# Per-batch adapter-selected linear map with four-stream residual mixing of tokens

A Trainium2 kernel in raw Bass, and a series of changes to it. Each change is traced through the code, then its result is given.

For each of eight batches the Sync queue loads a selected weight set unit by unit together with the tokens. The Scalar engine rounds each piece into a high part, and the Vector engine subtracts to get the low part. The Tensor engine accumulates three products per chunk into the banks `acc[t]`, over four passes of eight units. The Scalar engine copies each finished pass into `cond`. The result is then transposed through `turn_ps` and projected to logits, and those logits weigh the residual mixing of the previous batch through the four slots of `piece`. Counting semaphores order everything between queues, and a last section for the final batch shares the work among all engines.

## The inputs

The reference program's inputs, by name, type and shape:

~~~text
x: float32 [8, 512, 2048]
itok_B_3_7: int32 [8]
L0_cond_weight: float32 [8, 2048, 2048]
L0_ffn_W_res: float32 [16, 2048]
L0_ffn_W_pre: float32 [4, 2048]
L0_ffn_W_post: float32 [4, 2048]
L0_ffn_H_res_base: float32 [4, 4]
L0_ffn_H_pre_base: float32 [4]
L0_ffn_H_post_base: float32 [4]
L0_ffn_gate: float32 [1]
L0_ffn_W_branch: float32 [512, 512]
~~~

## The kernel

This version passes the check below. Parts that the changes do not touch are left out, as marked.

~~~python
from contextlib import ExitStack
import numpy as np
import concourse.bass as bass
from concourse import mybir
F32 = mybir.dt.float32
F32R = mybir.dt.float32r
I32 = mybir.dt.int32
ACT = mybir.ActivationFunctionType
ALU = mybir.AluOpType
AX = mybir.AxisListType.X
P = 128
BATCHES, TOKENS, DIM = 8, 512, 2048
ADAPTERS = 8
STREAMS = 4
C = DIM // STREAMS
TILES = TOKENS // P
CHUNKS = DIM // P
UNIT_CHUNKS = 2
PASS_UNITS = CHUNKS // UNIT_CHUNKS
UNITS = STREAMS * PASS_UNITS
LO_SLOTS = 4
HI_SLOTS = 4
AHEAD = 2
NRES = STREAMS * STREAMS
NLOGIT = NRES + 2 * STREAMS
GATE = NLOGIT
MIX_PAIRS = TILES * 2
OUT_SLOTS = 4
RMS_EPS = 1.1920929e-07
TAU = 0.1
BLOCKS = 2
FAST = 24
FIRST_X = 3
CONSTANTS_AT = 6
WARM_UP = 40
TURN_AT = {True: (0, 1, 2, 3), False: (1, 5, 8, 11)}
PROJECT_AT = {True: (1, 2, 3, 4), False: (4, 8, 11, 15)}
SPLIT_AT = {True: (0, 0, 1, 1), False: (1, 3, 4, 6)}
GATHER_AT = 5
RMS_AT = 0
STATS_AT = 3
BLOCK_AT = (3, 12)
FAST_AT = ((5, 12), (13, 20))
FINAL_AT = 20
PRE_AT = (8, 12, 16, 24)
PRE_T_AT = (10, 14, 23, 26)
PRE_SPLIT_AT = (11, 15, 24, 27)
Y_AT = (13, 17, 25, 28)
MIX_AT = (21, 22, 24, 25, 26, 27, 29, 30)
RESIDUAL_AT = (14, 15, 16, 17, 24, 25, 26, 27)
STORE_AT = (23, 24, 26, 27, 28, 29, 31, 31)
DVE_STEPS = 404 + BLOCKS * FAST * 6
ASKS, DONES = 9, 10
END_VECTOR = (((0, 0), (0, 1)), ((1, 0), (1, 1)), ((2, 0), (2, 1)), ((3, 0),))
END_TENSOR = ((0, 2), (1, 2), (2, 2), (3, 1), (3, 2))
END_GPSIMD_TERMS = TILES * STREAMS - 2
ROWMAX, LOG, SUM, COLMAX, A, B, INV = range(7)
def build(nc, xt, xn, wt, ids, wall, base, wb, out):
    ctx = ExitStack()
    with ctx:
        def sb(name, shape, dt=F32):
            return ctx.enter_context(nc.sbuf_tensor(name, shape, dt))
        def ps(name, shape):
            return ctx.enter_context(nc.psum_tensor(name, shape, F32))
        def sem(name):
            return ctx.enter_context(nc.semaphore(name))
# ... lines 67 to 80 left out
        wall_sb = sb("wall_sb", [P, CHUNKS, 2 * NLOGIT], F32R)
        wb_sb = sb("wb_sb", [P, 2, C // P, C], F32R)
        wall_raw = cond[:, 1, 0, :, :].rearrange("p t c -> p (t c)")[:, 0:CHUNKS * NLOGIT]
        wall_raw = wall_raw.rearrange("p (k l) -> p k l", l=NLOGIT)
        wb_raw = cond[:, 1, 1, :, :]
        ident = sb("ident", [P, P])
        pair_sum = sb("pair_sum", [2 * NLOGIT, NLOGIT])
        base_sb = sb("base_sb", [P, NLOGIT + 1])
        logit = sb("logit", [P, TILES, NLOGIT])
        kern = sb("kern", [P, TILES * NRES])
        work = sb("work", [P, TILES * NRES])
        vec = sb("vec", [P, 7, TILES * STREAMS])
        ssq = sb("ssq", [P, TILES, STREAMS])
# ... lines 94 to 103 left out
        w_in = [sem(f"w_in{i}") for i in range(LO_SLOTS)]
        x_in = [sem(f"x_in{i}") for i in range(PASS_UNITS)]
        base_in, wall_in, wb_in = sem("base_in"), sem("wall_in"), sem("wb_in")
        const_hi, const_ready = sem("const_hi"), sem("const_ready")
        ident_zero, ident_ready = sem("ident_zero"), sem("ident_ready")
        w_hi_ready = sem("w_hi_ready")
        w_lo_ready = sem("w_lo_ready")
        x_hi_ready, x_lo_ready = sem("x_hi_ready"), sem("x_lo_ready")
        unit_done = sem("unit_done")
        acc_done = sem("acc_done")
        cond_ready = sem("cond_ready")
        acc_free = sem("acc_free")
        turn_done = sem("turn_done")
        cond_hi_ready, cond_lo_ready = sem("cond_hi_ready"), sem("cond_lo_ready")
        project_done = sem("project_done")
        logit_copied, logit_gathered = sem("logit_copied"), sem("logit_gathered")
        stats_read = sem("stats_read")
        act_ask, act_done = sem("act_ask"), sem("act_done")
        gate_exp, gate_ready = sem("gate_exp"), sem("gate_ready")
        pre_ready, pre_turned = sem("pre_ready"), sem("pre_turned")
        pre_hi_ready, pre_lo_ready = sem("pre_hi_ready"), sem("pre_lo_ready")
        y_ready = sem("y_ready")
# ... lines 126 to 134 left out
        block = ctx.enter_context(nc.Block())
        def wait_unit(eng, b, unit):
            n, u = divmod(unit, PASS_UNITS)
            if isinstance(b, int) and b * UNITS + unit < 0:
# ... lines 139 to 141 left out
            else:
                eng.wait_ge(acc_done, (b * STREAMS + n + 1) * TILES)
        def turned_jobs(plan, n, at):
            return [k for k, when in enumerate(plan[n == 0]) if when == at]
        def batches(eng, body, ending):
            for b in range(BATCHES):
                body(b, b % 2, b > 0)
            ending()
        @block.sync
        def _(sp):
            def index(value):
                return value if isinstance(value, int) else sp.snap(value)
            def adapter_of(b):
                return sp.value_load(ids[0:1, bass.ds(b, 1)], min_val=0, max_val=ADAPTERS - 1)
            def load_weights(adapter, b, unit):
                slot = unit % LO_SLOTS
                place = index(adapter * UNITS + unit % UNITS)
                wait_unit(sp, b, unit - LO_SLOTS)
                sp.dma_start(w_raw[:, slot, :, :],
                             wt[bass.ds(place, 1), :, :]
                             .rearrange("a p (k c) -> (a p) k c", k=UNIT_CHUNKS)
                             ).then_inc(w_in[slot], 16)
            def load_x(b, u, pieces_of=None):
                place = index(b * PASS_UNITS + u)
                if pieces_of is not None:
                    count = index(pieces_of * 2 * 16)
                wait_unit(sp, b - 1, 3 * PASS_UNITS + u)
                if pieces_of is not None:
                    for slot in range(OUT_SLOTS):
                        sp.wait_ge(stored[slot], count)
                sp.dma_start(x_raw[:, 2 * u:2 * u + 2, :],
                             xt[bass.ds(place, 1), :, :]
                             .rearrange("a p (k s) -> (a p) k s", k=UNIT_CHUNKS)
                             ).then_inc(x_in[u], 16)
            def load_last_residual(q):
                wait_unit(sp, BATCHES - 1, 3 * PASS_UNITS + q)
                sp.dma_start(end_out[:, 2 * q:2 * q + 2, :], rows(xn, (BATCHES - 1) * MIX_PAIRS + q)
                             ).then_inc(x_in[q], 16)
            def ending():
                load_last_residual(MIX_PAIRS - 1)
                for q in range(MIX_PAIRS):
                    t, p = divmod(q, 2)
                    streams = [(t, 2 * p), (t, 2 * p + 1)]
                    for n, group in enumerate(END_VECTOR):
                        if group[0] in streams:
                            sp.wait_ge(mixed, 1 + (BATCHES - 1) * MIX_PAIRS + n + 1)
                    for n, stream in enumerate(END_TENSOR):
                        if stream in streams:
                            sp.wait_ge(summed_copied, n + 1)
                    if q == MIX_PAIRS - 1:
                        sp.wait_ge(mixed, 1 + (BATCHES - 1) * MIX_PAIRS + len(END_VECTOR) + 1)
                    elif p == 1:
                        sp.wait_ge(terms_added, (t + 1) * STREAMS)
                    sp.dma_start(rows(out, (BATCHES - 1) * MIX_PAIRS + q),
                                 end_out[:, 2 * q:2 * q + 2, :]).then_inc(stored[q % OUT_SLOTS], 16)
            def rows(t, place):
                return t[bass.ds(place, 1), :, :].rearrange("a p (s c) -> (a p) s c", s=2)
            def body(b, parity, end):
                last = isinstance(b, int) and b == BATCHES - 1
                adapter = adapter_of(b)
                if not end:
                    for u in range(PASS_UNITS):
                        load_x(b, u)
                        if u < AHEAD + 2:
                            load_weights(adapter, b, u)
                        if u == 0:
                            sp.dma_start(base_sb[:], base.to_broadcast([P, NLOGIT + 1])
                                         ).then_inc(base_in, 16)
                    sp.dma_start(wall_raw, wall).then_inc(wall_in, 16)
                    sp.dma_start(wb_raw, wb).then_inc(wb_in, 16)
                else:
                    load_x(b, PASS_UNITS - 1)
                for U in range(UNITS):
                    unit = U + AHEAD + 1
                    if unit < UNITS and (end or U > 0):
                        load_weights(adapter, b, unit)
                    if not last:
                        if unit == UNITS - 1:
                            following = adapter_of(b + 1)
                        if unit >= UNITS:
                            load_weights(following, b, unit)
                    for q in range(MIX_PAIRS):
                        slot, use = q % OUT_SLOTS, q // OUT_SLOTS
                        if end and U == STORE_AT[q]:
                            place = index((b - 1) * MIX_PAIRS + q)
                            sp.wait_ge(mixed, 1 + (b - 1) * MIX_PAIRS + q + 1)
                            sp.dma_start(rows(out, place), piece[:, slot, :, :]
                                         ).then_inc(stored[slot], 16)
                        if end and U == RESIDUAL_AT[q]:
                            place = index((b - 1) * MIX_PAIRS + q)
                            if use > 0:
                                sp.wait_ge(stored[slot], ((b - 1) * 2 + 1) * 16)
                            sp.dma_start(piece[:, slot, :, :], rows(xn, place)
                                         ).then_inc(residual_in[slot], 16)
                    if not last and U > 3 * PASS_UNITS:
                        load_x(b + 1, U - 3 * PASS_UNITS - 1,
                               pieces_of=b if end and U == UNITS - 1 else None)
                    if last and U > 3 * PASS_UNITS:
                        load_last_residual(U - 3 * PASS_UNITS - 1)
            batches(sp, body, ending)
            for slot in range(OUT_SLOTS):
                sp.wait_ge(stored[slot], BATCHES * 2 * 16)
        @block.gpsimd
        def _(pool):
            nc.gpsimd.memset(ident[:], 0.0).then_inc(ident_zero, 1)
            pool.wait_ge(ident_zero, 1)
            nc.gpsimd.affine_select(out=ident[:], in_=ident[:], compare_op=ALU.not_equal,
                                    fill=1.0, base=0, pattern=[[-1, P]],
                                    channel_multiplier=1).then_inc(ident_ready, 1)
            def ending():
                first_tile = (BATCHES - 1) * TILES
                def pre_low(t):
                    pool.wait_ge(pre_hi_ready, first_tile + t + 1)
                    pool.wait_ge(pre_copied, t + 1)
                    nc.gpsimd.tensor_tensor(xpre_t[:, 1, :], xpre[:],
                                            xpre_t[:, 0, :].bitcast(F32), ALU.subtract
                                            ).then_inc(pre_lo_ready, 1)
                def add_y(t):
                    for i in range(STREAMS):
                        plane = t * STREAMS + i
                        pool.wait_ge(x_in[plane // 2], (BATCHES + 1) * 16)
                        pool.wait_ge(y_weighed, plane + 1)
                        nc.gpsimd.tensor_tensor(end_out[:, plane, :], end_out[:, plane, :],
                                                end_term[:, i, t, :], ALU.add
                                                ).then_inc(base_added, 1)
                def mix_stream(t):
                    plane = (t + 1) * STREAMS - 1
                    pool.wait_ge(base_added, plane + 1)
                    for j in range(min(STREAMS, END_GPSIMD_TERMS - t * STREAMS)):
                        pool.wait_ge(terms_ready, t * STREAMS + j + 1)
                        if j > 0:
                            pool.wait_ge(terms_added, t * STREAMS + j)
                        nc.gpsimd.tensor_tensor(end_out[:, plane, :], end_out[:, plane, :],
                                                end_term[:, j, t, :], ALU.add
                                                ).then_inc(terms_added, 1)
                pre_low(0)
                for t in range(TILES):
                    if t + 1 < TILES:
                        pre_low(t + 1)
                    add_y(t)
                for t in range(TILES):
                    mix_stream(t)
            ending()
        @block.scalar
        def _(act):
            nc.scalar.preload_act_table_set("natural_log_exp_and_others")
            def w_high(b, unit):
                act.wait_ge(w_in[unit % LO_SLOTS],
                            (b * (UNITS // LO_SLOTS) + unit // LO_SLOTS + 1) * 16)
                wait_unit(act, b, unit - HI_SLOTS)
                nc.scalar.activation(w_hi[:, unit % HI_SLOTS, :, :],
                                     w_raw[:, unit % LO_SLOTS, :, :], ACT.Copy
                                     ).then_inc(w_hi_ready, 1)
            def x_high(b, u):
                act.wait_ge(x_in[u], (b + 1) * 16)
                ks = slice(2 * u, 2 * u + 2)
                nc.scalar.activation(x_hi[:, ks, :], x_raw[:, ks, :], ACT.Copy
                                     ).then_inc(x_hi_ready, 1)
            def evacuate(b, parity, n, t):
                done = (b * STREAMS + n) * TILES + t + 1
                act.wait_ge(acc_done, done)
                if n == 0 and t == 0 and not (isinstance(b, int) and b == 0):
                    act.wait_ge(stats_read, b)
                if n == 0 and not (isinstance(b, int) and b < 2):
                    act.wait_ge(mixed, 1 + (b - 1) * MIX_PAIRS)
                nc.scalar.activation(cond[:, parity, n, t, :], acc[t][:], ACT.Copy
                                     ).then_inc(cond_ready, 1)
                act.wait_ge(cond_ready, done)
                nc.scalar.activation(acc[t][:], acc[t][:], ACT.Square,
                                     accum_out=ssq[:, t, n:n + 1]).then_inc(acc_free, 1)
            def tile_of_previous_pass(b, parity, n, t):
                if n > 0:
                    evacuate(b, parity, n - 1, t)
                else:
                    evacuate(b - 1, 1 - parity, STREAMS - 1, t)
            def ending():
                b, c = BATCHES, BATCHES - 1
                first_tile, job = c * TILES, (BATCHES * STREAMS - 1) * TILES
                asks, dones = c * ASKS, c * DONES
                def weigh(o, i, weight, signal):
                    nc.scalar.activation(o, i, ACT.Copy, scale=weight).then_inc(signal, 1)
                def split_pre(t):
                    act.wait_ge(pre_turned, first_tile + t + 1)
# ... lines 325 to 332 left out
                def weigh_streams(t):
                    for j in range(STREAMS):
                        weigh(end_term[:, j, t, :], end_c[:, j, t, :],
                              logit[:, t, NRES + j:NRES + j + 1], pre_weighed)
# ... lines 337 to 341 left out
                def mix_weight(t, i, j):
                    return kern[:, t * NRES + i * STREAMS + j:][:, 0:1]
                def diagonal(n, j):
                    t, i = END_TENSOR[n]
                    weigh(end_diagonal[:, n, j * P:(j + 1) * P], ident[:],
                          mix_weight(t, i, j), diagonal_ready)
# ... lines 348 to 360 left out
                for k in range(C // P):
                    act.wait_ge(turn_done, job + k + 1)
                    if k == 1:
                        act.wait_ge(y_ready, first_tile)
                    else:
                        act.wait_ge(project_done, job + max(0, k - 1))
                    nc.scalar.activation((cond_t, xpre_t)[k % 2][:, 0, :],
                                         (turn_ps, y_ps[0])[k % 2][:], ACT.Copy
                                         ).then_inc(cond_hi_ready, 1)
                    if k == 1:
                        act.wait_ge(cond_ready, job + TILES)
                        nc.scalar.activation(acc[TILES - 1][:], acc[TILES - 1][:], ACT.Square,
                                             accum_out=ssq[:, TILES - 1, STREAMS - 1:STREAMS]
# ... lines 374 to 377 left out
                answer_log_step(asks, 0)
                act.wait_ge(mixed, 1 + c * MIX_PAIRS)
                weigh_streams(0)
                for t in range(TILES):
# ... lines 382 to 396 left out
                copy_sum(len(END_TENSOR) - 1)
            def split_turned(job):
                act.wait_ge(turn_done, job + 1)
                if not (isinstance(job, int) and job == 0):
                    act.wait_ge(project_done, job)
                nc.scalar.activation(cond_t[:, 0, :], turn_ps[:], ACT.Copy
                                     ).then_inc(cond_hi_ready, 1)
            def answer(asked, o, i, func, scale=1.0):
                act.wait_ge(act_ask, asked)
                nc.scalar.activation(o, i, func, scale=scale).then_inc(act_done, 1)
            def copy_logits(b):
                act.wait_ge(project_done, b * STREAMS * TILES)
                nc.scalar.activation(xpre[0:2 * NLOGIT, :], logit_ps[0:2 * NLOGIT, :],
                                     ACT.Copy).then_inc(logit_copied, 1)
            def answer_rms(asks, dones):
                answer(asks + 1, vec[:, 1, 0:TILES], vec[:, 0, 0:TILES], ACT.Ln)
                act.wait_ge(act_done, dones + 1)
                nc.scalar.activation(vec[:, 2, 0:TILES], vec[:, 1, 0:TILES], ACT.Exp,
                                     scale=-0.5).then_inc(act_done, 1)
            def answer_softmaxes(asks):
                heads = logit[:, :, NRES:NLOGIT]
                answer(asks + 2, heads, heads, ACT.Exp)
# ... lines 419 to 426 left out
            def body(b, parity, end):
                last = isinstance(b, int) and b == BATCHES - 1
                if not end:
                    for u in range(FIRST_X):
                        x_high(b, u)
                        if u < AHEAD:
                            w_high(b, u)
                asks, dones = (b - 1) * ASKS, (b - 1) * DONES
                for U in range(UNITS):
                    n, u = divmod(U, PASS_UNITS)
                    if u == 0 and (n > 0 or end):
                        tile_of_previous_pass(b, parity, n, TILES - 1)
                    if U + AHEAD < UNITS:
                        w_high(b, U + AHEAD)
                    elif not last:
                        w_high(b + 1, U + AHEAD - UNITS)
                    for k in turned_jobs(SPLIT_AT, n, u):
                        if n > 0 or end:
                            split_turned((b * STREAMS + n - 1) * TILES + k)
                    if end and U == RMS_AT:
                        answer_rms(asks, dones)
                    if end and U == STATS_AT - 1:
                        copy_logits(b)
                    if end and U < 2:
                        x_high(b, PASS_UNITS - 2 + U)
                    if not last and U >= 3 * PASS_UNITS + 2:
                        x_high(b + 1, U - 3 * PASS_UNITS - 2)
                    if not end and U + AHEAD in range(FIRST_X, PASS_UNITS):
                        x_high(b, U + AHEAD)
                    if not end and U == CONSTANTS_AT:
                        act.wait_ge(wall_in, 16)
                        nc.scalar.activation(wall_sb[:, :, 0:NLOGIT], wall_raw, ACT.Copy
                                             ).then_inc(const_hi, 1)
                        act.wait_ge(wb_in, 16)
                        nc.scalar.activation(wb_sb[:, 0, :, :], wb_raw, ACT.Copy
                                             ).then_inc(const_hi, 1)
                        act.wait_ge(base_in, 16)
                        nc.scalar.activation(gate[:, 0:1], base_sb[:, GATE:GATE + 1], ACT.Exp,
                                             scale=-1.0).then_inc(gate_exp, 1)
                    if end and U == STATS_AT:
                        answer_softmaxes(asks)
                    if end and U in BLOCK_AT:
                        answer_log_step(asks, BLOCK_AT.index(U))
                    for t in range(TILES):
                        if end and U == PRE_SPLIT_AT[t]:
                            act.wait_ge(pre_turned, (b - 1) * TILES + t + 1)
                            if t > 0:
                                act.wait_ge(y_ready, (b - 1) * TILES + t)
                            nc.scalar.activation(xpre_t[:, 0, :], y_ps[t % 2][:], ACT.Copy
                                                 ).then_inc(pre_hi_ready, 1)
                    if u == PASS_UNITS - 1:
                        for t in range(TILES - 1):
                            evacuate(b, parity, n, t)
            batches(act, body, ending)
        @block.vector
        def _(dve):
            def w_low(b, unit):
                dve.wait_ge(w_hi_ready, b * UNITS + unit + 1)
                lo, hi = unit % LO_SLOTS, unit % HI_SLOTS
                nc.vector.tensor_tensor(w_lo[:, lo, :, :], w_raw[:, lo, :, :],
                                        w_hi[:, hi, :, :].bitcast(F32), ALU.subtract
                                        ).then_inc(w_lo_ready, 1)
            def x_low(b, u):
                dve.wait_ge(x_hi_ready, b * PASS_UNITS + u + 1)
                ks = slice(2 * u, 2 * u + 2)
                nc.vector.tensor_tensor(x_lo[:, ks, :], x_raw[:, ks, :],
                                        x_hi[:, ks, :].bitcast(F32), ALU.subtract
                                        ).then_inc(x_lo_ready, 1)
            def constants():
                dve.wait_ge(const_hi, 2)
                nc.vector.tensor_tensor(wall_sb[:, :, NLOGIT:2 * NLOGIT], wall_raw,
                                        wall_sb[:, :, 0:NLOGIT].bitcast(F32), ALU.subtract
                                        ).then_inc(const_ready, 1)
                nc.vector.tensor_tensor(wb_sb[:, 1, :, :], wb_raw,
                                        wb_sb[:, 0, :, :].bitcast(F32), ALU.subtract
                                        ).then_inc(const_ready, 1)
                dve.wait_ge(ident_ready, 1)
                nc.vector.tensor_tensor(pair_sum[:], ident[0:2 * NLOGIT, 0:NLOGIT],
                                        ident[0:2 * NLOGIT, NLOGIT:2 * NLOGIT], ALU.add
                                        ).then_inc(const_ready, 1)
                dve.wait_ge(gate_exp, 1)
                nc.vector.tensor_scalar(gate[:, 1:2], gate[:, 0:1], 1.0, None, ALU.add
                                        ).then_inc(gate_ready, 1)
                dve.wait_ge(gate_ready, 1)
                nc.vector.reciprocal(gate[:, 1:2], gate[:, 1:2]).then_inc(gate_ready, 1)
                dve.wait_ge(gate_ready, 2)
                nc.vector.tensor_scalar(gate[:, 2:3], gate[:, 1:2], -1.0, 1.0, ALU.mult,
                                        ALU.add).then_inc(mixed, 1)
                dve.wait_ge(mixed, 1)
            def turned_low(job):
                dve.wait_ge(cond_hi_ready, job + 1)
                nc.vector.tensor_tensor(cond_t[:, 1, :], turn_ps[:],
                                        cond_t[:, 0, :].bitcast(F32), ALU.subtract
                                        ).then_inc(cond_lo_ready, 1)
            def body(b, parity, end, alone=False):
                first = not end
# ... lines 523 to 525 left out
                def mark(ins):
                    ins.then_inc(step, 1)
                    count[0] += 1
                    return count[0]
                def after(number):
                    dve.wait_ge(step, c * DVE_STEPS + number)
                def link(ins):
                    after(mark(ins))
                asked = [0, 0]
                def ask(ins, dones=1):
                    ins.then_inc(act_ask, 1)
                    asked[1] += dones
                    dve.wait_ge(act_done, c * DONES + asked[1])
# ... lines 539 to 548 left out
                def small(k):
                    return vec[:, k, :].rearrange("p (t i) -> p t i", i=STREAMS)
                def over_rows(k):
                    return small(k).unsqueeze(3).to_broadcast([P, TILES, STREAMS, STREAMS])
                def over_columns(k):
                    return small(k).unsqueeze(2).to_broadcast([P, TILES, STREAMS, STREAMS])
                def mean_square():
                    dve.wait_ge(acc_free, b * STREAMS * TILES)
                    link(reduce(vec[:, 0, 0:TILES], ssq[:], AX, ALU.add))
                    nc.vector.tensor_scalar(vec[:, 0, 0:TILES], vec[:, 0, 0:TILES], 1.0 / DIM,
                                            RMS_EPS, ALU.mult, ALU.add).then_inc(act_ask, 1)
                    asked[1] += 2
                def statistics():
                    dve.wait_ge(act_done, c * DONES + asked[1])
                    ms, r0, t = vec[:, 0, 0:TILES], vec[:, 2, 0:TILES], vec[:, 4, 0:TILES]
                    link(tt(t, r0, r0, ALU.mult))
                    link(tt(t, t, ms, ALU.mult))
                    link(nc.vector.tensor_scalar(t, t, -0.5, 1.5, ALU.mult, ALU.add))
                    link(tt(vec[:, 5, 0:TILES], r0, t, ALU.mult))
                    dve.wait_ge(logit_gathered, b)
                    tt(logit[:], turn_ps[:, 0:TILES * NLOGIT].rearrange(
                        "p (t l) -> p t l", l=NLOGIT),
                       vec[:, 5, 0:TILES].unsqueeze(2).to_broadcast([P, TILES, NLOGIT]),
                       ALU.mult).then_inc(stats_read, 1)
                    dve.wait_ge(stats_read, b)
                    link(tt(logit[:], logit[:],
                            base_sb[:, 0:NLOGIT].unsqueeze(1).to_broadcast([P, TILES, NLOGIT]),
                            ALU.add))
                    link(reduce(head, heads, AX, ALU.max))
                    tt(heads, heads, head_b, ALU.subtract).then_inc(act_ask, 1)
                    asked[1] += 1
                    z = logit[:, :, 0:NRES]
                    link(nc.vector.tensor_scalar(z, z, 1.0 / TAU, None, ALU.mult))
# ... lines 582 to 656 left out
                def pre_low(t):
                    dve.wait_ge(pre_hi_ready, c * TILES + t + 1)
                    nc.vector.tensor_tensor(xpre_t[:, 1, :], y_ps[t % 2][:],
                                            xpre_t[:, 0, :].bitcast(F32), ALU.subtract
                                            ).then_inc(pre_lo_ready, 1)
# ... lines 662 to 686 left out
                def share_ending():
                    for k in range(C // P):
# ... lines 689 to 691 left out
                        nc.vector.tensor_tensor(parts[:, 1, :], (turn_ps, y_ps[0])[k % 2][:],
                                                parts[:, 0, :].bitcast(F32), ALU.subtract
                                                ).then_inc(cond_lo_ready, 1)
                        if k == 2:
                            mean_square()
# ... lines 697 to 707 left out
                    for group in END_VECTOR:
                        dve.wait_ge(base_added, max(t * STREAMS + i for t, i in group) + 1)
                        written = {}
                        for j in range(STREAMS):
                            for stream in group:
# ... lines 713 to 715 left out
                                if j == STREAMS - 1 and stream == group[-1]:
                                    ins.then_inc(mixed, 1)
                                else:
                                    written[stream] = mark(ins)
                    dve.wait_ge(terms_added, END_GPSIMD_TERMS)
                    for k in range(END_GPSIMD_TERMS, TILES * STREAMS):
# ... lines 722 to 724 left out
                        else:
                            ins.then_inc(mixed, 1)
                if alone:
                    share_ending()
                    return
                if first:
                    for u in range(FIRST_X):
                        x_low(b, u)
                        if u < AHEAD:
                            w_low(b, u)
                for U in range(UNITS):
                    n, u = divmod(U, PASS_UNITS)
                    if U + AHEAD < UNITS:
                        w_low(b, U + AHEAD)
                    if not last and U + AHEAD >= UNITS:
                        w_low(b + 1, U + AHEAD - UNITS)
                    if first and U + AHEAD in range(FIRST_X, PASS_UNITS):
                        x_low(b, U + AHEAD)
                    if first and U == CONSTANTS_AT:
                        constants()
                    for k in turned_jobs(SPLIT_AT, n, u):
                        if n > 0 or end:
                            turned_low((b * STREAMS + n - 1) * TILES + k)
                    if not last and U >= 3 * PASS_UNITS + 2:
                        x_low(b + 1, U - 3 * PASS_UNITS - 2)
                    if not end:
                        continue
                    if U == RMS_AT:
                        mean_square()
                    if U < 2:
                        x_low(b, PASS_UNITS - 2 + U)
                    if U == STATS_AT:
                        statistics()
                    for t in range(TILES):
                        if U == PRE_SPLIT_AT[t]:
                            pre_low(t)
                    for k in range(BLOCKS):
# ... lines 762 to 776 left out
                    assert count[0] == DVE_STEPS, count[0]
            batches(dve, body, lambda: body(BATCHES, 0, True, alone=True))
        @block.tensor
        def _(pe):
            def half_unit(b, U, half):
                n, u = divmod(U, PASS_UNITS)
                if not half:
                    pe.wait_ge(w_lo_ready, b * UNITS + U + 1)
                if n == 0 and not half:
                    pe.wait_ge(x_lo_ready, b * PASS_UNITS + u + 1)
                for t in range(half * TILES // 2, (half + 1) * TILES // 2):
                    if u == 0 and not (n == 0 and isinstance(b, int) and b == 0):
                        pe.wait_ge(acc_free, (b * STREAMS + n - 1) * TILES + t + 1)
                    rows = slice(t * P, (t + 1) * P)
                    for k in range(UNIT_CHUNKS):
                        chunk = UNIT_CHUNKS * u + k
                        wh, wl = w_hi[:, U % HI_SLOTS, k, :], w_lo[:, U % LO_SLOTS, k, :]
                        xh, xl = x_hi[:, chunk, rows], x_lo[:, chunk, rows]
                        for m, (stationary, moving) in enumerate(((xh, wh), (xh, wl), (xl, wh))):
                            mm = nc.tensor.matmul(acc[t][:], stationary, moving,
                                                  start=(chunk == 0 and m == 0),
                                                  stop=(chunk == CHUNKS - 1 and m == 2))
                    if u == PASS_UNITS - 1:
                        mm.then_inc(acc_done, 1)
                if half and u < PASS_UNITS - 1:
                    mm.then_inc(unit_done, 1)
            def turn(source, plane_job, k):
                if k == 0:
                    pe.wait_ge(cond_ready, plane_job + TILES)
                if not (isinstance(plane_job, int) and plane_job + k == 0):
                    pe.wait_ge(cond_lo_ready, plane_job + k)
                for t in range(TILES):
                    mm = nc.tensor.transpose(turn_ps[:, t * P:(t + 1) * P],
                                             source[:, t, k * P:(k + 1) * P], ident[:])
                mm.then_inc(turn_done, 1)
            def project(n, k, job, parts=cond_t):
                pe.wait_ge(cond_lo_ready, job + 1)
                chunk = n * (C // P) + k
                nc.tensor.matmul(logit_ps[0:2 * NLOGIT, :], wall_sb[:, chunk, :],
                                 parts[:, 0, :], start=(chunk == 0), stop=False,
                                 skip_group_check=True)
                mm = nc.tensor.matmul(logit_ps[0:NLOGIT, :], wall_sb[:, chunk, 0:NLOGIT],
                                      parts[:, 1, :], start=False, stop=(chunk == CHUNKS - 1),
                                      skip_group_check=True)
                mm.then_inc(project_done, 1)
            def gather(b):
                pe.wait_ge(logit_copied, b)
                for t in range(TILES):
                    mm = nc.tensor.matmul(turn_ps[:, t * NLOGIT:(t + 1) * NLOGIT],
# ... lines 826 to 828 left out
            def turn_pre(c, t):
                tile = c * TILES + t
                pe.wait_ge(pre_ready, tile + 1)
                pe.wait_ge(mixed, 1 + c * MIX_PAIRS + max(0, t - 1) * 2)
                for k in range(C // P):
                    cols = slice(k * P, (k + 1) * P)
                    mm = nc.tensor.transpose(y_ps[t % 2][:, cols], xpre[:, cols], ident[:])
                mm.then_inc(pre_turned, 1)
            def branch(c, t, bank):
                pe.wait_ge(pre_lo_ready, c * TILES + t + 1)
                for k in range(C // P):
                    cols = slice(k * P, (k + 1) * P)
# ... lines 841 to 846 left out
            def ending():
                first_tile, job = (BATCHES - 1) * TILES, (BATCHES * STREAMS - 1) * TILES
                def turn_last(k):
                    if k == 0:
                        pe.wait_ge(cond_ready, job + TILES - 1)
                    if k == 1:
                        pe.wait_ge(mixed, 1 + (BATCHES - 1) * MIX_PAIRS)
                    else:
                        pe.wait_ge(cond_lo_ready, job + max(0, k - 1))
                    for t in range(TILES):
                        if k == 0 and t == TILES - 1:
                            pe.wait_ge(cond_ready, job + TILES)
                        mm = nc.tensor.transpose((turn_ps, y_ps[0])[k % 2][:, t * P:(t + 1) * P],
                                                 end_c[:, STREAMS - 1, t, k * P:(k + 1) * P],
                                                 ident[:])
                    mm.then_inc(turn_done, 1)
                def turn_terms(t):
                    pe.wait_ge(pre_weighed, (t + 1) * STREAMS)
                    if t > 1:
                        pe.wait_ge(pre_copied, t - 1)
                    for k in range(C // P):
                        cols = slice(k * P, (k + 1) * P)
                        for j in range(STREAMS):
                            mm = nc.tensor.matmul(y_ps[t % 2][:, cols], end_term[:, j, t, cols],
                                                  ident[:], start=(j == 0),
                                                  stop=(j == STREAMS - 1))
                    mm.then_inc(pre_turned, 1)
                turn_last(0)
                for k in range(C // P):
                    if k + 1 < C // P:
                        turn_last(k + 1)
                    project(STREAMS - 1, k, job + k, (cond_t, xpre_t)[k % 2])
                gather(BATCHES)
                pe.wait_ge(acc_free, BATCHES * STREAMS * TILES)
                turn_terms(0)
                for t in range(TILES):
                    if t + 1 < TILES:
                        turn_terms(t + 1)
                    branch(BATCHES - 1, t, acc[t])
                for n, (t, i) in enumerate(END_TENSOR):
                    pe.wait_ge(base_added, (t + 1) * STREAMS)
                    nc.tensor.matmul(end_bank[n][:], ident[:], end_out[:, t * STREAMS + i, :],
                                     start=True, stop=False)
                for n, (t, i) in enumerate(END_TENSOR):
                    for j in range(STREAMS):
                        pe.wait_ge(diagonal_ready, n * STREAMS + j + 1)
                        mm = nc.tensor.matmul(end_bank[n][:],
                                              end_diagonal[:, n, j * P:(j + 1) * P],
                                              end_c[:, j, t, :], start=False,
                                              stop=(j == STREAMS - 1))
                    mm.then_inc(summed, 1)
            def body(b, parity, end):
                for H in range(2 * UNITS):
                    U, half = divmod(H, 2)
                    n = U // PASS_UNITS
                    half_unit(b, U, half)
                    if n > 0 or end:
                        job = (b * STREAMS + n - 1) * TILES
                        plane, side = (n - 1, parity) if n > 0 else (STREAMS - 1, 1 - parity)
                        at = H % (2 * PASS_UNITS)
                        for k in turned_jobs(PROJECT_AT, n, at):
                            project(plane, k, job + k)
                        for k in turned_jobs(TURN_AT, n, at):
                            if n == 1 and k == 0 and not end:
                                pe.wait_ge(const_ready, 3)
                            if n == 1 and k == 0 and end:
                                pe.wait_ge(stats_read, b)
                            turn(cond[:, side, plane, :, :], job, k)
                    if end and H == GATHER_AT:
                        gather(b)
                    for t in range(TILES):
                        if end and half and U == PRE_T_AT[t]:
                            turn_pre(b - 1, t)
                        if end and half and U == Y_AT[t]:
                            branch(b - 1, t, y_ps[t % 2])
            pe.wait_ge(ident_ready, 1)
            for _ in range(WARM_UP):
                nc.tensor.transpose(turn_ps[:, 0:P], ident[:], ident[:])
            batches(pe, body, ending)
def kernel(x, itok_B_3_7, L0_cond_weight, L0_ffn_W_res, L0_ffn_W_pre, L0_ffn_W_post,
# ... lines 927 to 949 left out
    args = [nc.dram_tensor(name, a.shape, mybir.dt.from_np(a.dtype), kind="ExternalInput").ap()
            for name, a in arrays.items()]
    out = nc.dram_tensor("out", (BATCHES * MIX_PAIRS, P, 2 * C), F32, kind="ExternalOutput").ap()
# ... lines 953 to 957 left out
~~~

## The check

Each version is built for the chip and then run in the instruction-level simulator with its race detector on. The run must end, and the outputs must be finite and agree with the reference within bounds. A version can fail by a data race (a PSUM bank conflict among them), a semaphore race, a deadlock, NaN or inf, wrong values, a read of memory that it has not written, or a refusal by the build. The simulator fills memory that was never written with NaN and refuses most reads of bytes that still belong to an earlier tile.

## Change 1, to the kernel above

~~~diff
--- before.py
+++ after.py
@@ -221,21 +221,19 @@
                         if unit >= UNITS:
                             load_weights(following, b, unit)
                     for q in range(MIX_PAIRS):
-                        slot, use = q % OUT_SLOTS, q // OUT_SLOTS
+                        place = (b - 1) * MIX_PAIRS + q
+                        slot, use = place % OUT_SLOTS, place // OUT_SLOTS
                         if end and U == STORE_AT[q]:
-                            place = index((b - 1) * MIX_PAIRS + q)
-                            sp.wait_ge(mixed, 1 + (b - 1) * MIX_PAIRS + q + 1)
+                            sp.wait_ge(mixed, 1 + place + 1)
                             sp.dma_start(rows(out, place), piece[:, slot, :, :]
                                          ).then_inc(stored[slot], 16)
                         if end and U == RESIDUAL_AT[q]:
-                            place = index((b - 1) * MIX_PAIRS + q)
                             if use > 0:
-                                sp.wait_ge(stored[slot], ((b - 1) * 2 + 1) * 16)
+                                sp.wait_ge(stored[slot], use * 16)
                             sp.dma_start(piece[:, slot, :, :], rows(xn, place)
                                          ).then_inc(residual_in[slot], 16)
                     if not last and U > 3 * PASS_UNITS:
-                        load_x(b + 1, U - 3 * PASS_UNITS - 1,
-                               pieces_of=b if end and U == UNITS - 1 else None)
+                        load_x(b + 1, U - 3 * PASS_UNITS - 1)
                     if last and U > 3 * PASS_UNITS:
                         load_last_residual(U - 3 * PASS_UNITS - 1)
             batches(sp, body, ending)
~~~

The change numbers piece slots and uses by the global place, waits on stored[slot] for use * 16, and drops the pieces_of argument from the load_x call. Two things are to be checked: whether use * 16 covers every earlier store from the piece slot being refilled, and whether the x_raw load at the last unit is ordered after all it depends on without the pieces_of wait.

`place` is a Python integer, because `batches` loops over `range(BATCHES)`. MIX_PAIRS is 8 and OUT_SLOTS is 4, so `place % OUT_SLOTS` equals the old `q % OUT_SLOTS`. Exactly `place // OUT_SLOTS` earlier places used the slot, each with one store that adds 16. In batch 3, q = 6 is place 22: slot 2, use 5, wait 80, for places 2, 6, 10, 14 and 18. The newest store, q = 2, is issued at U = 26 like this load, and the q loop meets 2 before 6. No further store of that slot is out, so 80 means that all five have completed.

At U = 31 `load_x` writes `x_raw` chunks 12 and 13, read by `x_high` and `x_low` for u = 6. Its `wait_unit` call still names unit 30. The Tensor engine reaches that unit after unit 6, which awaited `x_lo_ready` at 8b + 7. The stores behind the removed wait on `stored` read `piece`, not `x_raw`. The removed count, 32b, now stands before the next batch's loads for q = 0 to 3, where use is 2b.

Verdict: it passes the check.

Result: the version passed the check.

## Change 2, to the kernel above

~~~diff
--- before.py
+++ after.py
@@ -37,6 +37,8 @@
 PROJECT_AT = {True: (1, 2, 3, 4), False: (4, 8, 11, 15)}
 SPLIT_AT = {True: (0, 0, 1, 1), False: (1, 3, 4, 6)}
 GATHER_AT = 5
+TAKE_AT = (3, 6, 9, 12)
+LOW_AT = (2, 4, 5, 7)
 RMS_AT = 0
 STATS_AT = 3
 BLOCK_AT = (3, 12)
@@ -84,6 +86,7 @@
         wall_raw = wall_raw.rearrange("p (k l) -> p k l", l=NLOGIT)
         wb_raw = cond[:, 1, 1, :, :]
         ident = sb("ident", [P, P])
+        minus_ident = sb("minus_ident", [P, P], F32R)
         pair_sum = sb("pair_sum", [2 * NLOGIT, NLOGIT])
         base_sb = sb("base_sb", [P, NLOGIT + 1])
         logit = sb("logit", [P, TILES, NLOGIT])
@@ -116,6 +119,8 @@
         turn_done = sem("turn_done")
         cond_hi_ready, cond_lo_ready = sem("cond_hi_ready"), sem("cond_lo_ready")
         project_done = sem("project_done")
+        minus_ready = sem("minus_ready")
+        turn_taken, turn_lowered = sem("turn_taken"), sem("turn_lowered")
         logit_copied, logit_gathered = sem("logit_copied"), sem("logit_gathered")
         stats_read = sem("stats_read")
         act_ask, act_done = sem("act_ask"), sem("act_done")
@@ -401,6 +406,10 @@
                     act.wait_ge(project_done, job)
                 nc.scalar.activation(cond_t[:, 0, :], turn_ps[:], ACT.Copy
                                      ).then_inc(cond_hi_ready, 1)
+            def low_turned(taken):
+                act.wait_ge(turn_taken, taken + 1)
+                nc.scalar.activation(cond_t[:, 1, :], turn_ps[:], ACT.Copy
+                                     ).then_inc(turn_lowered, 1)
             def answer(asked, o, i, func, scale=1.0):
                 act.wait_ge(act_ask, asked)
                 nc.scalar.activation(o, i, func, scale=scale).then_inc(act_done, 1)
@@ -440,6 +449,8 @@
                         w_high(b, U + AHEAD)
                     elif not last:
                         w_high(b + 1, U + AHEAD - UNITS)
+                    if n > 0 and u in LOW_AT:
+                        low_turned((b * (STREAMS - 1) + n - 1) * TILES + LOW_AT.index(u))
                     for k in turned_jobs(SPLIT_AT, n, u):
                         if n > 0 or end:
                             split_turned((b * STREAMS + n - 1) * TILES + k)
@@ -460,6 +471,9 @@
                         act.wait_ge(wb_in, 16)
                         nc.scalar.activation(wb_sb[:, 0, :, :], wb_raw, ACT.Copy
                                              ).then_inc(const_hi, 1)
+                        act.wait_ge(ident_ready, 1)
+                        nc.scalar.activation(minus_ident[:], ident[:], ACT.Copy, scale=-1.0
+                                             ).then_inc(minus_ready, 1)
                         act.wait_ge(base_in, 16)
                         nc.scalar.activation(gate[:, 0:1], base_sb[:, GATE:GATE + 1], ACT.Exp,
                                              scale=-1.0).then_inc(gate_exp, 1)
@@ -743,8 +757,8 @@
                     if first and U == CONSTANTS_AT:
                         constants()
                     for k in turned_jobs(SPLIT_AT, n, u):
-                        if n > 0 or end:
-                            turned_low((b * STREAMS + n - 1) * TILES + k)
+                        if n == 0 and end:
+                            turned_low((b * STREAMS - 1) * TILES + k)
                     if not last and U >= 3 * PASS_UNITS + 2:
                         x_low(b + 1, U - 3 * PASS_UNITS - 2)
                     if not end:
@@ -800,17 +814,29 @@
                         mm.then_inc(acc_done, 1)
                 if half and u < PASS_UNITS - 1:
                     mm.then_inc(unit_done, 1)
+            def low_is_out(job):
+                b, n, k = job // (STREAMS * TILES), job // TILES % STREAMS, job % TILES
+                if n == STREAMS - 1:
+                    pe.wait_ge(cond_lo_ready, b * TILES + k + 1)
+                else:
+                    pe.wait_ge(turn_lowered, (b * (STREAMS - 1) + n) * TILES + k + 1)
+            def take(job):
+                if job == 0:
+                    pe.wait_ge(minus_ready, 1)
+                pe.wait_ge(cond_hi_ready, job + 1)
+                nc.tensor.matmul(turn_ps[:], minus_ident[:], cond_t[:, 0, :], start=False,
+                                 stop=True, skip_group_check=True).then_inc(turn_taken, 1)
             def turn(source, plane_job, k):
                 if k == 0:
                     pe.wait_ge(cond_ready, plane_job + TILES)
-                if not (isinstance(plane_job, int) and plane_job + k == 0):
-                    pe.wait_ge(cond_lo_ready, plane_job + k)
+                if plane_job + k > 0:
+                    low_is_out(plane_job + k - 1)
                 for t in range(TILES):
                     mm = nc.tensor.transpose(turn_ps[:, t * P:(t + 1) * P],
                                              source[:, t, k * P:(k + 1) * P], ident[:])
                 mm.then_inc(turn_done, 1)
             def project(n, k, job, parts=cond_t):
-                pe.wait_ge(cond_lo_ready, job + 1)
+                low_is_out(job)
                 chunk = n * (C // P) + k
                 nc.tensor.matmul(logit_ps[0:2 * NLOGIT, :], wall_sb[:, chunk, :],
                                  parts[:, 0, :], start=(chunk == 0), stop=False,
@@ -851,8 +877,10 @@
                         pe.wait_ge(cond_ready, job + TILES - 1)
                     if k == 1:
                         pe.wait_ge(mixed, 1 + (BATCHES - 1) * MIX_PAIRS)
+                    elif k == 0:
+                        low_is_out(job - 1)
                     else:
-                        pe.wait_ge(cond_lo_ready, job + max(0, k - 1))
+                        low_is_out(job + k - 2)
                     for t in range(TILES):
                         if k == 0 and t == TILES - 1:
                             pe.wait_ge(cond_ready, job + TILES)
@@ -906,6 +934,8 @@
                         at = H % (2 * PASS_UNITS)
                         for k in turned_jobs(PROJECT_AT, n, at):
                             project(plane, k, job + k)
+                        if n > 0 and at in TAKE_AT:
+                            take(job + TAKE_AT.index(at))
                         for k in turned_jobs(TURN_AT, n, at):
                             if n == 1 and k == 0 and not end:
                                 pe.wait_ge(const_ready, 3)
~~~

The change forms the low part of most turned chunks by accumulating minus_ident times cond_t into turn_ps and copying it out on the Scalar engine. Two things are to be checked: whether the start=False matmul in take adds to all four transposed blocks of turn_ps, and whether the counts in low_is_out name the right increment of cond_lo_ready or turn_lowered for each job.

`take` writes 512 fp32 columns of `turn_ps` with one matmul, so they are one 2 KiB bank. `turn` fills them with four transposes of 128 columns, each starting afresh. The Trainium skill's page on PSUM says that a starting write clears the written bits of the whole bank in its quadrants and sets only its own columns. After t = 3 only columns 384 to 511 have their bits set. The `start=False` matmul therefore adds there, but overwrites columns 0 to 383 with minus `cond_t[:, 0, :]`.

`turned_low`, or `share_ending` for the last batch, raises `cond_lo_ready` 4 times a batch, for stream 3, and job k of that stream awaits `b * TILES + k + 1`. `low_turned` raises `turn_lowered` 12 times a batch. Job 24 (b = 1, n = 2, k = 0) awaits 21, which is 12 + 8 + 1. The counts are right.

What arrives on time is wrong: for token tiles 0 to 2 of streams 0 to 2 the low part is minus the high part. In `project` the high weight times the high part cancels, and the logits are wrong.

Verdict: it gives wrong values.

Result: the version gave wrong values.

~~~text
output 0 (8, 512, 2048): relative error 3.655e-01 (under 2e-2 is asked for); farthest at (1, 270, 1397): 2.685239315032959 for -2.8311643600463867
~~~

## Change 3, to the kernel above

~~~diff
--- before.py
+++ after.py
@@ -33,6 +33,9 @@
 FIRST_X = 3
 CONSTANTS_AT = 6
 WARM_UP = 40
+VECTOR_SUBS = (0, 1)
+GPSIMD_SUBS = tuple(U for U in range(UNITS) if U not in VECTOR_SUBS)
+VS, GS = len(VECTOR_SUBS), len(GPSIMD_SUBS)
 TURN_AT = {True: (0, 1, 2, 3), False: (1, 5, 8, 11)}
 PROJECT_AT = {True: (1, 2, 3, 4), False: (4, 8, 11, 15)}
 SPLIT_AT = {True: (0, 0, 1, 1), False: (1, 3, 4, 6)}
@@ -54,6 +57,8 @@
 END_VECTOR = (((0, 0), (0, 1)), ((1, 0), (1, 1)), ((2, 0), (2, 1)), ((3, 0),))
 END_TENSOR = ((0, 2), (1, 2), (2, 2), (3, 1), (3, 2))
 END_GPSIMD_TERMS = TILES * STREAMS - 2
+PARTS = 2
+W_PARTS = X_PARTS = UNIT_CHUNKS * PARTS
 ROWMAX, LOG, SUM, COLMAX, A, B, INV = range(7)
 def build(nc, xt, xn, wt, ids, wall, base, wb, out):
     ctx = ExitStack()
@@ -107,7 +112,7 @@
         const_hi, const_ready = sem("const_hi"), sem("const_ready")
         ident_zero, ident_ready = sem("ident_zero"), sem("ident_ready")
         w_hi_ready = sem("w_hi_ready")
-        w_lo_ready = sem("w_lo_ready")
+        w_lo_vector, w_lo_gpsimd = sem("w_lo_vector"), sem("w_lo_gpsimd")
         x_hi_ready, x_lo_ready = sem("x_hi_ready"), sem("x_lo_ready")
         unit_done = sem("unit_done")
         acc_done = sem("acc_done")
@@ -248,6 +253,23 @@
             nc.gpsimd.affine_select(out=ident[:], in_=ident[:], compare_op=ALU.not_equal,
                                     fill=1.0, base=0, pattern=[[-1, P]],
                                     channel_multiplier=1).then_inc(ident_ready, 1)
+            def w_low(b, unit):
+                pool.wait_ge(w_hi_ready, b * UNITS + unit + 1)
+                lo, hi = unit % LO_SLOTS, unit % HI_SLOTS
+                for k in range(UNIT_CHUNKS):
+                    for part in range(PARTS):
+                        cols = slice(part * C // PARTS, (part + 1) * C // PARTS)
+                        nc.gpsimd.tensor_tensor(w_lo[:, lo, k, cols], w_raw[:, lo, k, cols],
+                                                w_hi[:, hi, k, cols].bitcast(F32), ALU.subtract
+                                                ).then_inc(w_lo_gpsimd, 1)
+            def x_low(b, u):
+                pool.wait_ge(x_hi_ready, b * PASS_UNITS + u + 1)
+                for k in range(2 * u, 2 * u + 2):
+                    for part in range(PARTS):
+                        cols = slice(part * TOKENS // PARTS, (part + 1) * TOKENS // PARTS)
+                        nc.gpsimd.tensor_tensor(x_lo[:, k, cols], x_raw[:, k, cols],
+                                                x_hi[:, k, cols].bitcast(F32), ALU.subtract
+                                                ).then_inc(x_lo_ready, 1)
             def ending():
                 first_tile = (BATCHES - 1) * TILES
                 def pre_low(t):
@@ -281,7 +303,16 @@
                     add_y(t)
                 for t in range(TILES):
                     mix_stream(t)
-            ending()
+            def body(b, parity, end):
+                last = isinstance(b, int) and b == BATCHES - 1
+                for U in range(UNITS):
+                    if U + AHEAD in GPSIMD_SUBS:
+                        w_low(b, U + AHEAD)
+                    if end and U < 2:
+                        x_low(b, PASS_UNITS - 2 + U)
+                    if U >= 3 * PASS_UNITS + 2 and not last:
+                        x_low(b + 1, U - 3 * PASS_UNITS - 2)
+            batches(pool, body, ending)
         @block.scalar
         def _(act):
             nc.scalar.preload_act_table_set("natural_log_exp_and_others")
@@ -485,13 +516,13 @@
                 lo, hi = unit % LO_SLOTS, unit % HI_SLOTS
                 nc.vector.tensor_tensor(w_lo[:, lo, :, :], w_raw[:, lo, :, :],
                                         w_hi[:, hi, :, :].bitcast(F32), ALU.subtract
-                                        ).then_inc(w_lo_ready, 1)
+                                        ).then_inc(w_lo_vector, 1)
             def x_low(b, u):
                 dve.wait_ge(x_hi_ready, b * PASS_UNITS + u + 1)
                 ks = slice(2 * u, 2 * u + 2)
                 nc.vector.tensor_tensor(x_lo[:, ks, :], x_raw[:, ks, :],
                                         x_hi[:, ks, :].bitcast(F32), ALU.subtract
-                                        ).then_inc(x_lo_ready, 1)
+                                        ).then_inc(x_lo_ready, X_PARTS)
             def constants():
                 dve.wait_ge(const_hi, 2)
                 nc.vector.tensor_tensor(wall_sb[:, :, NLOGIT:2 * NLOGIT], wall_raw,
@@ -734,7 +765,7 @@
                             w_low(b, u)
                 for U in range(UNITS):
                     n, u = divmod(U, PASS_UNITS)
-                    if U + AHEAD < UNITS:
+                    if U + AHEAD in VECTOR_SUBS:
                         w_low(b, U + AHEAD)
                     if not last and U + AHEAD >= UNITS:
                         w_low(b + 1, U + AHEAD - UNITS)
@@ -745,14 +776,10 @@
                     for k in turned_jobs(SPLIT_AT, n, u):
                         if n > 0 or end:
                             turned_low((b * STREAMS + n - 1) * TILES + k)
-                    if not last and U >= 3 * PASS_UNITS + 2:
-                        x_low(b + 1, U - 3 * PASS_UNITS - 2)
                     if not end:
                         continue
                     if U == RMS_AT:
                         mean_square()
-                    if U < 2:
-                        x_low(b, PASS_UNITS - 2 + U)
                     if U == STATS_AT:
                         statistics()
                     for t in range(TILES):
@@ -780,10 +807,14 @@
         def _(pe):
             def half_unit(b, U, half):
                 n, u = divmod(U, PASS_UNITS)
-                if not half:
-                    pe.wait_ge(w_lo_ready, b * UNITS + U + 1)
+                if half:
+                    pass
+                elif U in VECTOR_SUBS:
+                    pe.wait_ge(w_lo_vector, b * VS + VECTOR_SUBS.index(U) + 1)
+                else:
+                    pe.wait_ge(w_lo_gpsimd, (b * GS + GPSIMD_SUBS.index(U) + 1) * W_PARTS)
                 if n == 0 and not half:
-                    pe.wait_ge(x_lo_ready, b * PASS_UNITS + u + 1)
+                    pe.wait_ge(x_lo_ready, (b * PASS_UNITS + u + 1) * X_PARTS)
                 for t in range(half * TILES // 2, (half + 1) * TILES // 2):
                     if u == 0 and not (n == 0 and isinstance(b, int) and b == 0):
                         pe.wait_ge(acc_free, (b * STREAMS + n - 1) * TILES + t + 1)
~~~

The change moves most w_low and x_low subtractions to GpSimd in parts, with w_lo_vector and w_lo_gpsimd replacing w_lo_ready. Two things are to be checked: whether x_lo_ready, raised by both engines, reaches each count awaited in half_unit only when that unit of x_lo is complete, and whether GpSimd's w_low writes each w_lo slot only after the matmuls have finished reading it.

X_PARTS is 4. In batch 0 the Vector engine issues all eight `x_low`, three up front and five at U = 1 to 5, each adding 4: 32 in all. Later batches come from GpSimd, four quarter instructions per unit, in the order 0 to 7. GpSimd's first, `x_low(1, 0)`, awaits `x_hi_ready` at 9. The Scalar engine gives that at U = 26, behind its `evacuate` waits on `acc_done` at U = 7, and those matmuls had awaited `x_lo_ready` at 32. The two engines' increments therefore never mix, and each `(b * PASS_UNITS + u + 1) * X_PARTS` means complete units.

GpSimd's `w_low` awaits `w_hi_ready` at `b * UNITS + unit + 1`. `w_high` raises it in unit order, after `wait_unit(act, b, unit - HI_SLOTS)`. Both slot counts are 4, so that unit is the last reader of the same `w_lo` slot. GpSimd serves units 2 to 31, 30 units of 4 increments a batch, and Vector serves units 0 and 1 through its up-front and U = 30, 31 calls. `half_unit` awaits `b * VS` and `b * GS` counts with VS = 2 and GS = 30.

Verdict: it passes the check.

Result: the version passed the check.
